# A change to a kernel

A Trainium2 kernel in Tile for eight cores. Each change is traced through the code before it is run; then its result is given, and at the end why.

## The inputs

From the reference program:

~~~python
kernel_name = 'mk_seq_postln_d1_jaxref_r4_1e0df5'
~~~

The reference program's inputs, by name, type and shape, before any split over the cores:

~~~text
L0_attn_x: bfloat16 [16, 1024, 256]
L0_attn_Wi: bfloat16 [256, 256]
L0_attn_bi: bfloat16 [256]
L0_attn_Wg: bfloat16 [256, 256]
L0_attn_bg: bfloat16 [256]
L0_attn_Wo: bfloat16 [256, 256]
L0_attn_bo: bfloat16 [256]
L0_ffn_sim_matrix: bfloat16 [256, 8]
L0_ffn_gates: bfloat16 [8]
L0_ffn_q_proj: bfloat16 [8, 256, 128]
L0_ffn_k_proj: bfloat16 [8, 256, 128]
L0_ffn_v_proj: bfloat16 [8, 256, 128]
L0_ffn_o_proj: bfloat16 [8, 128, 256]
~~~

## The kernel

This version passes the check below.

~~~python
import math
from concourse import mybir, bass
from concourse.libnrt import (
    PhysicalAddress,
    get_dma_mask_from_physical,
    logical_to_physical_core_id,
)
F32 = mybir.dt.float32
BF = mybir.dt.bfloat16
AF = mybir.ActivationFunctionType
ALU = mybir.AluOpType
AX = mybir.AxisListType
NS = 2
NT = 8
C = 256
E = 8
D = 128
GRP = 4
NEG = -1e30
def input_shard_spec():
    return {"L0_attn_x": (("core_a", "core_b", "hbm"), None, None)}
def kernel(tc, ins, outs):
    nc = tc.nc
    out = outs[0]
    x_in = ins["L0_attn_x"]
    with (
        tc.sbuf_pool(name="const", bufs=1) as cp,
        tc.sbuf_pool(name="work", bufs=2) as wp,
        tc.psum_pool(name="ps", bufs=6) as pp,
        tc.psum_pool(name="psm", bufs=2) as pm,
        tc.tile_pool(name="dram", bufs=4, space=bass.MemoryType.DRAM) as dp,
    ):
        _body(tc, nc, ins, x_in, out, cp, wp, pp, pm, dp)
class Streams:
    LAT = 130.0
    HOLD = {"DVE": 300.0, "ACT": 150.0, "POOL": 300.0, "SP": 300.0}
    def __init__(self, slots):
        self.slots = {k: [0.0] * n for k, n in slots.items()}
        self.keys = {}
        self.items = []
        self.free = {}
        self.end = 0.0
        self.cur = None
        self.urgent = None
    def add(self, gen, ready=0.0):
        self.items.append([gen, ready, None])
    def spawn(self, gen):
        self.items.insert(self.items.index(self.cur) + 1, [gen, self.end, None])
    def hold(self, eng):
        if self.urgent not in self.keys:
            return self.HOLD.get(eng, 50.0) * 3
        return self.HOLD.get(eng, 50.0)
    def rel(self, kind, n=1):
        self.slots[kind] += [self.end] * n
    def put(self, key):
        self.keys[key] = self.end
    def spawn_low(self, gen):
        self.items.append([gen, self.end, None])
    def _advance(self, it):
        self.cur = it
        it[2] = next(it[0], None)
        if it[2] is None:
            self.items.remove(it)
    def run(self):
        while self.items:
            best = {}
            for it in list(self.items):
                if it[2] is None:
                    self.end = it[1]
                    self._advance(it)
                while it[2] is not None and it[2][0] == "need" and it[2][1] in self.keys:
                    it[1] = max(it[1], self.keys[it[2][1]])
                    self.end = it[1]
                    self._advance(it)
                if it[2] is None or it[2][0] == "need":
                    continue
                _, eng, dur, acq, lat = it[2]
                t = max(self.free.get(eng, 0.0), it[1])
                if acq is not None:
                    kind, n = acq
                    av = sorted(self.slots[kind])
                    if len(av) < n:
                        continue
                    t = max(t, av[n - 1])
                if eng not in best or eng == "-" and t < best[eng][0] or t < best[eng][0] - self.hold(eng) or t + dur < best[eng][0]:
                    best[eng] = (t, it)
            if not best:
                assert not self.items, "no stream can go on"
                return
            t, it = min(best.values(), key=lambda v: v[0])
            _, eng, dur, acq, lat = it[2]
            if acq is not None:
                kind, n = acq
                self.slots[kind] = sorted(self.slots[kind])[n:]
            if eng != "-":
                self.free[eng] = t + dur
            self.end = it[1] = t + dur + lat
            self._advance(it)
def op(eng, dur, acq=None, lat=Streams.LAT):
    if eng == "-":
        lat = 0.0
    return ("op", eng, dur, acq, lat)
def mm(cols, acq=None, lat=Streams.LAT):
    return op("PE", cols * 0.52, acq, lat)
def need(key):
    return ("need", key)
def _body(tc, nc, ins, x_in, out, cp, wp, pp, pm, dp):
    V, S, G, P = nc.vector, nc.scalar, nc.gpsimd, nc.tensor
    def ps(shape, dt=F32):
        return pp.tile(shape, dt, name="ps")
    ident = cp.tile([128, 128], BF, name="ident")
    G.memset(ident[:], 0.0)
    G.affine_select(out=ident[:], in_=ident[:], compare_op=ALU.not_equal, fill=1.0, base=0,
                    pattern=[[-1, 128]], channel_multiplier=1)
    x_tok = [cp.tile([128, NT, C], BF, name=f"x_tok{s}") for s in range(NS)]
    wnat = {}
    for n in ("Wi", "Wg", "Wo"):
        wnat[n] = cp.tile([128, 2, C], BF, name=f"nat{n}")
    def load_x(s, g):
        nc.sync.dma_start(
            out=x_tok[s][:, g * 4:(g + 1) * 4, :],
            in_=x_in[s, g * 512:(g + 1) * 512, :].rearrange("(i p) c -> p i c", p=128),
        )
    load_x(0, 0)
    sim = cp.tile([128, 2, E], BF, name="sim")
    nc.scalar.dma_start(out=sim[:], in_=ins["L0_ffn_sim_matrix"].rearrange("(k p) e -> p k e", p=128))
    for n in ("Wg", "Wi", "Wo"):
        nc.scalar.dma_start(out=wnat[n][:], in_=ins[f"L0_attn_{n}"].rearrange("(k p) d -> p k d", p=128))
    brow = cp.tile([6, 128], BF, name="brow")
    for j, n in enumerate(("bi", "bg", "bo")):
        nc.sync.dma_start(out=brow[2 * j:2 * j + 2, :], in_=ins[f"L0_attn_{n}"].rearrange("(k p) -> k p", p=128))
    load_x(0, 1)
    bo_pad = cp.tile([128, C], BF, name="bo_pad")
    G.memset(bo_pad[:], 0.0)
    nc.sync.dma_start(out=bo_pad[0:1, :], in_=ins["L0_attn_bo"].rearrange("(o c) -> o c", o=1))
    gt = cp.tile([128, E], BF, name="gt")
    nc.sync.dma_start(out=gt[:], in_=ins["L0_ffn_gates"].rearrange("(o e) -> o e", o=1).to_broadcast([128, E]))
    load_x(1, 0)
    wqkv = cp.tile([128, E, 2, 3, D], BF, name="wqkv")
    o_sb = cp.tile([128, E, C], BF, name="o_sb")
    def load_w(j, n):
        for k in range(2):
            nc.sync.dma_start(
                out=wqkv[:, :, k, j, :],
                in_=ins[f"L0_ffn_{n}_proj"][:, k * 128:(k + 1) * 128, :].rearrange("e p d -> p e d"),
            )
    load_w(0, "q")
    load_x(1, 1)
    load_w(1, "k")
    load_w(2, "v")
    nc.sync.dma_start(out=o_sb[:], in_=ins["L0_ffn_o_proj"].rearrange("e p c -> p e c"))
    zer = cp.tile([128, 128], BF, name="zer")
    V.memset(zer[:], 0.0)
    p_z = ps([128, 512])
    for _ in range(7):
        P.matmul(p_z[:], zer[:], zer[:].unsqueeze(1).to_broadcast([128, 4, 128]), start=True, stop=True)
    warm = cp.tile([128, 1], F32, name="warm")
    V.memset(warm[:], 0.0)
    S.activation(warm[:], warm[:], AF.Tanh)
    ones = cp.tile([128, 128], BF, name="ones")
    V.memset(ones[:], 1.0)
    onesf = cp.tile([128, 128], F32, name="onesf")
    V.memset(onesf[:], 1.0)
    mqk = cp.tile([128, 128], BF, name="mqk")
    V.memset(mqk[:], 0.0)
    tri8 = cp.tile([128, E, E], F32, name="tri8")
    V.memset(tri8[:], 1.0)
    nhalf = cp.tile([128, 8], F32, name="nhalf")
    V.memset(nhalf[:], -0.5)
    phalf = cp.tile([128, 8], F32, name="phalf")
    V.memset(phalf[:], 0.5)
    G.affine_select(out=tri8[:], in_=tri8[:], compare_op=ALU.is_gt, fill=0.0, base=0,
                    pattern=[[1, E], [-1, E]], channel_multiplier=0)
    G.affine_select(out=mqk[:], in_=mqk[:], compare_op=ALU.is_ge, fill=NEG, base=0,
                    pattern=[[-1, 128]], channel_multiplier=1)
    wT = {n: cp.tile([128, 2, C], BF, name=f"T{n}") for n in wnat}
    bcol = cp.tile([128, 6], F32, name="bcol")
    bgh = cp.tile([128, 2], F32, name="bgh")
    sgat = cp.tile([128, E], F32, name="sgat")
    simf = cp.tile([128, 2, E], F32, name="simf")
    sq = cp.tile([128, 2, E], F32, name="sq")
    nrm = cp.tile([128, E], F32, name="nrm")
    sn = cp.tile([128, 2, E], F32, name="sn")
    mean = cp.tile([128, E], F32, name="mean")
    sn16 = cp.tile([128, 2, 2, E], BF, name="sn16")
    gmat = cp.tile([128, 2, E], F32, name="gmat")
    g16 = cp.tile([128, 2, 2, E], BF, name="g16")
    bobc = cp.tile([128, 2, 128], BF, name="bobc")
    cst = cp.tile([128, E], F32, name="cst")
    run = Streams({"ps": 6, "A": 3, "yr": 3, "H": 2, "G0": 2, "G1": 2, "T": 8, "pr": 3, "PT": 3, "aoe": 3, "xm": 2, "mbc": 2, "wbc": 3})
    run.urgent = ("xm", 0, 0, 0)
    rel, put, spawn, spawn_low = run.rel, run.put, run.spawn, run.spawn_low
    def weights():
        def one(n):
            yield mm(512, ("ps", 1))
            p_t = ps([128, 2, C], BF)
            for k in range(2):
                for e in range(2):
                    P.transpose(p_t[:, k, e * 128:(e + 1) * 128], wnat[n][:, e, k * 128:(k + 1) * 128], ident[:])
            yield op("DVE", 335)
            V.tensor_copy(wT[n][:], p_t[:])
            rel("ps")
            put(n)
        def bias():
            yield op("PE", 100, ("ps", 1))
            p_b = ps([128, 6], BF)
            P.transpose(p_b[:], brow[:], ident[:6, :6])
            yield op("DVE", 80)
            V.tensor_copy(bcol[:], p_b[:])
            rel("ps")
            yield op("DVE", 80)
            V.tensor_scalar(bgh[:], bcol[:, 2:4], 0.5, None, op0=ALU.mult)
            put("bias")
        run.add(one("Wg"), 3400)
        run.add(prep(), 3600)
        run.add(stage1(0, 0), 3450)
        run.add(bias(), 3800)
        run.add(one("Wi"), 3900)
        run.add(one("Wo"), 5200)
    def prep():
        yield op("DVE", 80)
        V.tensor_copy(simf[:], sim[:])
        yield op("DVE", 90)
        V.tensor_tensor(sq[:], simf[:], simf[:], ALU.mult)
        yield op("PE", 150, ("ps", 1))
        p_n = ps([128, E])
        for k in range(2):
            P.matmul(p_n[:], onesf[:], sq[:, k, :], start=k == 0, stop=k == 1)
        yield op("DVE", 80)
        V.tensor_copy(nrm[:], p_n[:])
        rel("ps")
        yield op("POOL", 1620)
        G.tensor_tensor(nrm[:], nrm[:], phalf[:], ALU.pow)
        yield op("DVE", 80)
        V.tensor_scalar(nrm[:], nrm[:], 1e-12, None, op0=ALU.max)
        yield op("DVE", 120)
        V.reciprocal(nrm[:], nrm[:])
        yield op("DVE", 90)
        V.tensor_tensor(sn[:], simf[:], nrm[:].unsqueeze(1).to_broadcast([128, 2, E]), ALU.mult)
        yield op("PE", 150, ("ps", 1))
        p_m = ps([128, E])
        for k in range(2):
            P.matmul(p_m[:], onesf[:], sn[:, k, :], start=k == 0, stop=k == 1)
        yield op("DVE", 80)
        V.tensor_scalar(mean[:], p_m[:], 1.0 / C, None, op0=ALU.mult)
        rel("ps")
        yield op("DVE", 90)
        V.tensor_tensor(sn[:], sn[:], mean[:].unsqueeze(1).to_broadcast([128, 2, E]), ALU.subtract)
        yield op("DVE", 90)
        V.tensor_copy(sn16[:, :, 0, :], sn[:])
        yield op("DVE", 90)
        V.tensor_tensor(sn16[:, :, 1, :], sn[:], sn16[:, :, 0, :], ALU.subtract)
        yield need("bias")
        yield op("DVE", 330)
        for k in range(2):
            V.tensor_scalar(bobc[:, k, :], ones[:], bcol[:, 4 + k:5 + k], None, op0=ALU.mult)
        yield op("PE", 400, ("ps", 1))
        p_g = ps([128, 3, 2, E])
        for hh in range(2):
            for k in range(2):
                P.matmul(p_g[:, hh], wnat["Wo"][:, k, hh * 128:(hh + 1) * 128], sn16[:, k, :, :], start=k == 0, stop=k == 1)
        for k in range(2):
            P.matmul(p_g[:, 2], bobc[:, k, :], sn16[:, k, :, :], start=k == 0, stop=k == 1)
        yield op("DVE", 160)
        V.tensor_copy(gmat[:], p_g[:, 0:2, 0, :])
        V.tensor_copy(cst[:], p_g[:, 2, 0, :])
        yield op("DVE", 170)
        V.tensor_tensor(gmat[:], gmat[:], p_g[:, 0:2, 1, :], ALU.add)
        V.tensor_tensor(cst[:], cst[:], p_g[:, 2, 1, :], ALU.add)
        rel("ps")
        yield op("DVE", 80)
        V.tensor_copy(g16[:, :, 0, :], gmat[:])
        yield op("DVE", 90)
        V.tensor_tensor(g16[:, :, 1, :], gmat[:], g16[:, :, 0, :], ALU.subtract)
        put("prep")
        yield op("ACT", 100)
        S.activation(sgat[:], gt[:], AF.Tanh, scale=0.5)
        yield op("DVE", 80)
        V.tensor_scalar(sgat[:], sgat[:], 0.5, 0.5, op0=ALU.mult, op1=ALU.add)
        put("sgat")
    x1 = [cp.tile([128, NT, C], BF, name=f"x1_{s}") for s in range(NS)]
    qT = [cp.tile([128, 1024], BF, name=f"qT{s}") for s in range(NS)]
    kT = [cp.tile([128, 1024], BF, name=f"kT{s}") for s in range(NS)]
    vv = [cp.tile([128, NT, D], BF, name=f"vv{s}") for s in range(NS)]
    VMIN = 1e-24 * 1e-5 / C
    scale = 1.0 / math.sqrt(D)
    carry = [cp.tile([128, 2], F32, name=f"carry{s}") for s in range(NS)]
    m_bc = {}
    w_bc = {}
    xm_t = {}
    def stage1(s, g):
        yield op("-", 0, ("A", 1))
        yield op("-", 0, ("H", 1))
        yield mm(1024, ("ps", 1))
        p_t = ps([128, 2, 512], BF)
        xT = wp.tile([128, 2, 512], BF, name="xT")
        for k in range(2):
            for i in range(4):
                P.transpose(p_t[:, k, i * 128:(i + 1) * 128], x_tok[s][:, g * 4 + i, k * 128:(k + 1) * 128], ident[:])
        yield op("ACT", 480)
        S.copy(xT[:, 0, :], p_t[:, 0, :])
        yield op("ACT", 480)
        S.copy(xT[:, 1, :], p_t[:, 1, :])
        rel("ps")
        first = (s, g) == (0, 0)
        hF = wp.tile([128, 2, 512], F32, name="hF")
        hB = wp.tile([128, 2, 512], BF, name="hB")
        hL = wp.tile([128, 2, 512], BF, name="hL")
        pu = {}
        def inp(e):
            yield need("Wi")
            yield mm(1024, ("ps", 1))
            p_u = ps([128, 512])
            for k in range(2):
                P.matmul(p_u[:], wT["Wi"][:, k, e * 128:(e + 1) * 128], xT[:, k, :], start=k == 0, stop=k == 1)
            pu[e] = p_u
            put(("u", s, g, e))
        def gate(e):
            yield op("-", 0, (f"G{e}", 1))
            om = wp.tile([128, 512], F32, name=f"om{e}")
            th = wp.tile([128, 512], F32, name=f"th{e}")
            yield need("Wg")
            yield need("bias")
            yield mm(1024, ("ps", 1))
            p_g = ps([128, 512])
            for k in range(2):
                P.matmul(p_g[:], wT["Wg"][:, k, e * 128:(e + 1) * 128], xT[:, k, :], start=k == 0, stop=k == 1)
            yield op("ACT", 570)
            S.activation(th[:], p_g[:], AF.Tanh, bias=bgh[:, e:e + 1], scale=0.5)
            rel("ps")
            yield need(("u", s, g, e))
            p_u = pu[e]
            yield op("POOL", 577)
            G.tensor_scalar(om[:], th[:], -0.5, 0.5, op0=ALU.mult, op1=ALU.add)
            if first:
                yield op("DVE", 663)
                V.scalar_tensor_tensor(om[:], p_u[:], bcol[:, e:e + 1], om[:], op0=ALU.add, op1=ALU.mult)
            else:
                ub = wp.tile([128, 512], F32, name="ub", bufs=1)
                yield op("ACT", 560)
                S.activation(ub[:], p_u[:], AF.Identity, bias=bcol[:, e:e + 1])
                yield op("POOL", 1110)
                G.tensor_tensor(om[:], ub[:], om[:], ALU.mult)
            rel("ps")
            yield op("DVE" if first else "POOL", 335 if first else 577, lat=0)
            (V if first else G).tensor_scalar(th[:], th[:], 0.5, 0.5, op0=ALU.mult, op1=ALU.add)
            if g == 1:
                yield need(("h", s, 0, e))
            yield op("DVE", 1120)
            init = 0.0 if g == 0 else carry[s][:, e:e + 1]
            V.tensor_tensor_scan(hF[:, e, :], th[:], om[:], init, ALU.mult, ALU.add)
            rel(f"G{e}")
            put(("hs", s, g, e))
            if g == 0:
                yield op("POOL", 95)
                G.tensor_copy(carry[s][:, e:e + 1], hF[:, e, 511:512])
            put(("h", s, g, e))
            yield op("ACT", 520)
            S.copy(hB[:, e, :], hF[:, e, :])
            put(("hB", s, g, e))
            if e == 0 or not first:
                yield op("POOL", 1105)
                G.tensor_tensor(hL[:, e, :], hF[:, e, :], hB[:, e, :], ALU.subtract)
            else:
                yield op("DVE", 620)
                V.tensor_tensor(hL[:, e, :], hF[:, e, :], hB[:, e, :], ALU.subtract)
            put(("hL", s, g, e))
        spawn(inp(1))
        spawn(inp(0))
        spawn(gate(1))
        spawn(gate(0))
        yield need(("hs", s, g, 0))
        yield mm(2048, ("ps", 2))
        ys = []
        for j in range(2):
            p_y = ps([128, 2, C])
            ys.append(p_y)
            P.matmul(p_y[:], ones[:], bo_pad[:].unsqueeze(1).to_broadcast([128, 2, C]), start=True, stop=False)
            P.matmul(p_y[:], ident[:], x_tok[s][:, g * 4 + 2 * j:g * 4 + 2 * j + 2, :], start=False, stop=False)
            if j == 0:
                yield op("PE", 0)
        mv = wp.tile([128, 4, 2], F32, name="mv1", bufs=3)
        st = wp.tile([128, 4, 6], F32, name="st1", bufs=3)
        for k in range(2):
            yield need(("hB", s, g, k))
            if k == 0:
                yield need("Wo")
            yield mm(1024)
            for i in range(4):
                P.matmul(ys[i // 2][:, i % 2, :], hB[:, k, i * 128:(i + 1) * 128], wT["Wo"][:, k, :],
                         start=False, stop=k == 1 and i % 2 == 1)
        def logits():
            yield need("prep")
            yield need(("hL", s, g, 0))
            yield need(("hL", s, g, 1))
            yield op("PE", 900, ("ps", 1))
            p_l = ps([128, 4, 2, E])
            for i in range(4):
                tt = slice(i * 128, (i + 1) * 128)
                for k in range(2):
                    P.matmul(p_l[:, i, :, :], xT[:, k, tt], sn16[:, k, :, :], start=k == 0, stop=False)
                for k in range(2):
                    P.matmul(p_l[:, i, :, :], hB[:, k, tt], g16[:, k, :, :], start=False, stop=False)
                for k in range(2):
                    P.matmul(p_l[:, i, 0, :], hL[:, k, tt], g16[:, k, 0, :], start=False, stop=k == 1)
            L = wp.tile([128, 4, E], F32, name="L", bufs=3)
            yield op("DVE", 100)
            V.tensor_tensor(L[:], p_l[:, :, 1, :], cst[:].unsqueeze(1).to_broadcast([128, 4, E]), ALU.add)
            yield op("DVE", 100)
            V.tensor_tensor(L[:], p_l[:, :, 0, :], L[:], ALU.add)
            rel("ps")
            rel("H")
            Ls[s, g] = L
            put(("L", s, g))
        spawn(logits())
        for i in range(4):
            yield op("DVE", 331, lat=130 if i == 3 else 0)
            V.bn_stats(st[:, i, :], ys[i // 2][:, i % 2, :])
        yield op("DVE", 300)
        for i in range(4):
            V.bn_aggr(mv[:, i, :], st[:, i, :])
        sv = wp.tile([128, 4], F32, name="sv", bufs=3)
        yield op("POOL", 1130)
        G.tensor_scalar(sv[:], mv[:, :, 1], VMIN, None, op0=ALU.max)
        G.tensor_tensor(sv[:], sv[:], nhalf[:, :4], ALU.pow)
        def norm():
            rstd = wp.tile([128, 4], F32, name="rstd", bufs=3)
            nmr = wp.tile([128, 4], F32, name="nmr", bufs=3)
            yield op("POOL", 1320)
            G.tensor_scalar(rstd[:], mv[:, :, 1], 1e-5, None, op0=ALU.add)
            G.tensor_scalar(nmr[:], mv[:, :, 0], -1.0, None, op0=ALU.mult)
            G.tensor_tensor(rstd[:], rstd[:], nhalf[:, :4], ALU.pow)
            G.tensor_tensor(nmr[:], nmr[:], rstd[:], ALU.mult)
            for i in range(4):
                yield op("ACT", 451)
                S.activation(x1[s][:, g * 4 + i, :], ys[i // 2][:, i % 2, :], AF.Identity,
                             bias=nmr[:, i:i + 1], scale=rstd[:, i:i + 1])
                if i % 2:
                    rel("ps")
            put(("x1", s, g))
        spawn(norm())
        yield need(("L", s, g))
        yield need("sgat")
        L = Ls[s, g]
        yield op("DVE", 110)
        V.scalar_tensor_tensor(L[:], L[:], 1.0 / math.sqrt(C), sv[:].unsqueeze(2).to_broadcast([128, 4, E]),
                               op0=ALU.mult, op1=ALU.mult)
        yield op("DVE", 110)
        V.tensor_tensor(L[:], L[:], sgat[:].unsqueeze(1).to_broadcast([128, 4, E]), ALU.subtract)
        df = wp.tile([128, 4, E, E], F32, name="df", bufs=1)
        eq = wp.tile([128, 4, E, E], F32, name="eq", bufs=1)
        rank = wp.tile([128, 4, E], F32, name="rank")
        m0 = wp.tile([128, 4, E], F32, name="m0")
        cnt = wp.tile([128, 4], F32, name="cnt")
        two = wp.tile([128, 4], F32, name="two")
        mask = wp.tile([128, E, 4], BF, name="mask", bufs=3)
        mask_ie = mask[:].rearrange("p e i -> p i e")
        yield op("DVE", 420)
        V.tensor_tensor(df[:], L[:].unsqueeze(2).to_broadcast([128, 4, E, E]),
                        L[:].unsqueeze(3).to_broadcast([128, 4, E, E]), ALU.subtract)
        V.tensor_scalar(m0[:], L[:], 0.0, None, op0=ALU.is_gt)
        yield op("DVE", 1500)
        V.scalar_tensor_tensor(eq[:], df[:], 0.0, tri8[:].unsqueeze(1).to_broadcast([128, 4, E, E]),
                               op0=ALU.is_equal, op1=ALU.mult)
        V.tensor_reduce(cnt[:], m0[:], AX.X, ALU.add)
        V.scalar_tensor_tensor(eq[:], df[:], 0.0, eq[:], op0=ALU.is_gt, op1=ALU.add)
        V.tensor_scalar(two[:], cnt[:], 0.0, 2.0, op0=ALU.is_equal, op1=ALU.mult)
        V.tensor_reduce(rank[:], eq[:], AX.X, ALU.add)
        V.tensor_tensor(cnt[:], cnt[:], two[:], ALU.add)
        yield op("DVE", 110)
        V.tensor_tensor(mask_ie, rank[:], cnt[:].unsqueeze(2).to_broadcast([128, 4, E]), ALU.is_lt)
        masks[s, g] = mask
        put(("mask", s, g))
        if (s, g) != (0, 0):
            m_bc[s, g] = yield from spread(mask, "m", 2, ("mbc", 1))
            put(("bc", s, g))
        def weigh():
            rl = wp.tile([128, 4, E], F32, name="rl")
            mx = wp.tile([128, 4], F32, name="mx")
            ex = wp.tile([128, 4, E], F32, name="ex")
            sm = wp.tile([128, 4], F32, name="sm")
            wgt = wp.tile([128, E, 4], BF, name="wgt")
            yield op("DVE", 100)
            V.tensor_scalar(rl[:], L[:], 0.0, None, op0=ALU.max)
            yield op("DVE", 100)
            V.tensor_reduce(mx[:], rl[:], AX.X, ALU.max)
            yield op("DVE", 100)
            V.tensor_tensor(rl[:], rl[:], mx[:].unsqueeze(2).to_broadcast([128, 4, E]), ALU.subtract)
            yield op("ACT", 120)
            S.activation(ex[:], rl[:], AF.Exp)
            yield op("DVE", 100)
            V.tensor_tensor(ex[:], ex[:], mask_ie, ALU.mult)
            yield op("DVE", 100)
            V.tensor_reduce(sm[:], ex[:], AX.X, ALU.add)
            yield op("DVE", 100)
            V.reciprocal(sm[:], sm[:])
            yield op("DVE", 100)
            V.tensor_tensor(wgt[:].rearrange("p e i -> p i e"), ex[:],
                            sm[:].unsqueeze(2).to_broadcast([128, 4, E]), ALU.mult)
            w_bc[s, g] = yield from spread(wgt, "w", 3, ("wbc", 1))
            put(("w", s, g))
            rel("A")
        spawn(weigh())
    def spread(t, name, bufs, acq):
        yield op("PE", 150, ("ps", 1))
        p_m = ps([32, 128], BF)
        P.transpose(p_m[:], t[:].rearrange("p e i -> p (e i)"), ident[:])
        rows = wp.tile([32, 128], BF, name=f"rows_{name}")
        yield op("DVE", 131)
        V.tensor_copy(rows[:], p_m[:])
        rel("ps")
        scr = dp.tile([32, 128], BF, name=f"scr_{name}")
        yield op("SP", 600, lat=2600)
        nc.sync.dma_start(out=scr[:], in_=rows[:])
        yield op("SP", 600, acq, lat=1000)
        bc = wp.tile([128, E, 512], BF, name=f"bc_{name}", bufs=bufs)
        for h in range(2):
            if h:
                yield op("SP", 600, lat=3000)
            nc.sync.dma_start(out=bc[:, h * 4:(h + 1) * 4, :].rearrange("p e t -> p (e t)"),
                              in_=scr[h * 16:(h + 1) * 16, :].rearrange("(o r) t -> o (r t)", o=1).to_broadcast([128, E * 256]))
        return bc
    def masked(s, g):
        yield need(("x1", s, g))
        yield op("-", 0, ("xm", 1))
        yield mm(1024, ("ps", 1))
        p_t = ps([128, 2, 512], BF)
        x1T = wp.tile([128, 2, 512], BF, name="x1T", bufs=1)
        for k in range(2):
            for i in range(4):
                P.transpose(p_t[:, k, i * 128:(i + 1) * 128], x1[s][:, g * 4 + i, k * 128:(k + 1) * 128], ident[:])
        yield op("ACT", 480)
        S.copy(x1T[:, 0, :], p_t[:, 0, :])
        yield op("ACT", 480)
        S.copy(x1T[:, 1, :], p_t[:, 1, :])
        rel("ps")
        xm = wp.tile([128, E, 2, 512], BF, name="xm")
        xm_t[s, g] = xm
        if (s, g) == (0, 0):
            yield need(("mask", s, g))
            yield op("-", 0, ("mbc", 1))
            bc = wp.tile([128, E, 512], BF, name="bc_m")
            mask = masks[s, g]
            def one(e):
                yield mm(512, ("ps", 1))
                p_b = ps([128, 512])
                for i in range(4):
                    P.matmul(p_b[:, i * 128:(i + 1) * 128], mask[:, e, i:i + 1].to_broadcast([128, 128]), ident[:],
                             start=True, stop=True)
                yield op("ACT", 480)
                S.copy(bc[:, e, :], p_b[:])
                rel("ps")
                yield op("DVE", 602)
                V.tensor_tensor(xm[:, e, :, :], x1T[:], bc[:, e, :].unsqueeze(1).to_broadcast([128, 2, 512]), ALU.mult)
                put(("xm", s, g, e))
                if e == E - 1:
                    rel("mbc")
            for e in reversed(range(E)):
                spawn(one(e))
        else:
            yield need(("bc", s, g))
            def part(es, eng, dur, t):
                for e in es:
                    yield op(eng, dur, lat=0)
                    t.tensor_tensor(xm[:, e, :, :], x1T[:], m_bc[s, g][:, e, :].unsqueeze(1).to_broadcast([128, 2, 512]), ALU.mult)
                    put(("xm", s, g, e))
                put(("xmd", s, g, eng))
            spawn(part((0, 1, 2, 4, 5, 6), "DVE", 602, V))
            spawn(part((3, 7), "POOL", 2200, G))
            yield need(("xmd", s, g, "POOL"))
            yield need(("xmd", s, g, "DVE"))
            yield op("-", 0)
            rel("mbc")
    def moe():
        for s in range(NS):
            for g in range(2):
                yield need(("xm", s, g, 0))
                xm = xm_t[s, g]
                for j, dst in ((0, qT), (1, kT)):
                    p_q = pm.tile([128, 512], F32, name="psm")
                    for e in range(E):
                        yield need(("xm", s, g, e))
                        for k in range(2):
                            yield mm(512, lat=0)
                            P.matmul(p_q[:], wqkv[:, e, k, j, :], xm[:, e, k, :], start=e + k == 0, stop=e + k == E)
                    run.end += Streams.LAT
                    spawn(evac(dst[s][:, g * 512:(g + 1) * 512], p_q[:], ("qk", s, g, j), scale if j == 0 else 1.0))
                p_v = pm.tile([128, 4, D], F32, name="psm")
                for i in range(4):
                    for e in range(E):
                        if e % 2 == 0:
                            yield mm(512, lat=0)
                        for k in range(2):
                            P.matmul(p_v[:, i, :], xm[:, e, k, i * 128:(i + 1) * 128], wqkv[:, e, k, 2, :],
                                     start=e + k == 0, stop=e + k == E)
                rel("xm")
                run.end += Streams.LAT
                spawn(evac(vv[s][:, g * 4:(g + 1) * 4, :], p_v[:], ("moe", s, g)))
    def evac(dst, src, key=None, mul=1.0):
        yield op("ACT", 480)
        S.activation(dst, src, AF.Copy, scale=mul)
        if key is not None:
            put(key)
    def attn_tile(c, s, qi, i_c):
        yield need(("qk", s, qi // 4, 0))
        yield need(("qk", s, qi // 4, 1))
        yield op("-", 0, ("T", 1))
        if i_c == 0:
            ots[c] = wp.tile([128, chunks[c][2], C], BF, name=f"ot{chunks[c][2]}", bufs=2 if chunks[c][2] > 1 else 4)
        ot_dst = ots[c][:, i_c, :]
        nk = qi + 1
        nb = (nk + 3) // 4
        i = qi % 4
        yield op("-", 0, ("pr", 1))
        pr = wp.tile([128, 1024], BF, name="pr", bufs=3)
        yield mm(nk * 128 + 128, ("ps", nb))
        rm = wp.tile([128, 2], F32, name="rm", bufs=8)
        pss = []
        for b in range(nb):
            n = min(4, nk - 4 * b) * 128
            p_s = ps([128, 512])
            last = b == nb - 1
            P.matmul(p_s[:, :n], qT[s][:, qi * 128:(qi + 1) * 128], kT[s][:, b * 512:b * 512 + n], start=True, stop=not last)
            if last:
                P.matmul(p_s[:, n - 128:n], ident[:], mqk[:], start=False, stop=True)
            pss.append((p_s, n))
        for b, (p_s, n) in enumerate(pss):
            yield op("DVE", 65 + 1.04 * n)
            V.tensor_reduce(rm[:, b:b + 1], p_s[:, :n], AX.X, ALU.max, negate=True)
        if nb == 2:
            yield op("DVE", 70)
            V.tensor_tensor(rm[:, 0:1], rm[:, 0:1], rm[:, 1:2], ALU.min)
        rs = wp.tile([128, 2], F32, name="rs", bufs=8)
        for b, (p_s, n) in enumerate(pss):
            yield op("ACT", 200 + 0.83 * n)
            S.activation(pr[:, b * 512:b * 512 + n], p_s[:, :n], AF.Exp, bias=rm[:, 0:1],
                         accum_out=rs[:, b:b + 1])
            rel("ps")
        dg = wp.tile([128, 128], BF, name="dg", bufs=8)
        if nb == 2:
            yield op("DVE", 70)
            V.tensor_tensor(rs[:, 0:1], rs[:, 0:1], rs[:, 1:2], ALU.add)
        yield op("DVE", 75)
        V.reciprocal(rs[:, 0:1], rs[:, 0:1])
        yield op("POOL", 210)
        G.tensor_scalar(dg[:], ident[:], rs[:, 0:1], None, op0=ALU.mult)
        yield op("-", 0, ("PT", 1))
        PT = wp.tile([128, NT, 128], BF, name="PT", bufs=3)
        pts = []
        for b in range(nb):
            n = min(4, nk - 4 * b)
            yield mm(n * 128, ("ps", 1))
            p_t = ps([128, 4, 128])
            for j in range(n):
                kb = 4 * b + j
                P.matmul(p_t[:, j, :], pr[:, kb * 128:(kb + 1) * 128], dg[:], start=True, stop=True)
            pts.append((p_t, n))
            if b == 1 and s == 1:
                yield op("DVE", 65 + 133 * n)
                V.tensor_copy(PT[:, 4 * b:4 * b + n, :], p_t[:, :n, :])
            else:
                yield op("ACT", 50 + 106 * n, lat=130 if b == nb - 1 else 0)
                S.copy(PT[:, 4 * b:4 * b + n, :], p_t[:, :n, :])
            rel("ps")
        rel("pr")
        yield need(("moe", s, qi // 4))
        yield mm(nk * 128, ("ps", 1))
        p_o = ps([128, 128])
        for kb in range(nk):
            P.matmul(p_o[:], vv[s][:, kb, :], PT[:, kb, :], start=kb == 0, stop=kb == nk - 1)
        rel("PT")
        ao = wp.tile([128, 128], BF, name="ao", bufs=8)
        yield op("ACT", 160)
        S.copy(ao[:], p_o[:])
        rel("ps")
        yield need(("w", s, qi // 4))
        wb = w_bc[s, qi // 4]
        late = s == 1 and qi < 4
        if late:
            if not arena:
                yield op("-", 0, ("mbc", 1))
                arena.append(wp.tile([128, E, 512], BF, name="bc_m"))
            aoe = arena[0][:, :, qi * 128:(qi + 1) * 128]
        else:
            yield op("-", 0, ("aoe", 1))
            aoe = wp.tile([128, E, 128], BF, name="aoe", bufs=3)
        yield op("DVE", 600)
        V.tensor_tensor(aoe[:] if not late else aoe, ao[:].unsqueeze(1).to_broadcast([128, E, 128]),
                        wb[:, :, i * 128:(i + 1) * 128], ALU.mult)
        (spawn_low if late else spawn)(attn_out(c, s, qi, ot_dst, aoe, late))
    def attn_out(c, s, qi, ot_dst, aoe, late):
        pe_res = s == 1
        yield mm(4 * 256, ("ps", 1), 0)
        y = ps([128, C])
        for e in range(E):
            if e == 4:
                yield mm(5 * 256 if pe_res else 4 * 256)
            P.matmul(y[:], aoe[:, e, :], o_sb[:, e, :], start=e == 0, stop=pe_res is False and e == E - 1)
        if pe_res:
            P.matmul(y[:], ident[:], x1[s][:, qi, :], start=False, stop=True)
        if not late:
            rel("aoe")
        if pe_res:
            yr = y
        else:
            yield op("DVE", 331, ("yr", 1))
            yr = wp.tile([128, C], F32, name="yr", bufs=3)
            V.tensor_tensor(yr[:], y[:], x1[s][:, qi, :], ALU.add)
            rel("ps")
        st = wp.tile([128, 6], F32, name="st2", bufs=8)
        yield op("DVE", 331)
        V.bn_stats(st[:], yr[:])
        mv = wp.tile([128, 2], F32, name="mv2", bufs=8)
        yield op("DVE", 75)
        V.bn_aggr(mv[:], st[:])
        rstd = wp.tile([128, 1], F32, name="rstd2", bufs=8)
        nmr = wp.tile([128, 1], F32, name="nmr2", bufs=8)
        yield op("POOL", 900)
        G.tensor_scalar(rstd[:], mv[:, 1:2], 1e-5, None, op0=ALU.add)
        G.tensor_tensor(rstd[:], rstd[:], nhalf[:, :1], ALU.pow)
        G.tensor_scalar(nmr[:], mv[:, 0:1], rstd[:], -1.0, op0=ALU.mult, op1=ALU.mult)
        yield op("ACT", 451)
        S.activation(ot_dst, yr[:], AF.Identity, bias=nmr[:], scale=rstd[:])
        rel("ps" if pe_res else "yr")
        rel("T")
        wleft[s, qi // 4] -= 1
        if wleft[s, qi // 4] == 0:
            rel("wbc")
        left[c] -= 1
        if left[c] == 0:
            yield op("POOL", 700)
            finish_chunk(c)
    arena = []
    ots = {}
    wleft = {(s, g): 4 for s in range(NS) for g in range(2)}
    Ls = {}
    masks = {}
    pid = nc.sync.partition_id()
    chunks = [(0, 0, 4), (0, 4, 4), (1, 0, 2), (1, 2, 2), (1, 4, 1), (1, 5, 1), (1, 6, 1), (1, 7, 1)]
    recv = [nc.dram_tensor(f"recv{c}", [128, 7, n, C], BF) for c, (_, _, n) in enumerate(chunks)]
    with tc.collective(replica_groups=[list(range(8))], shared_outs=[r[:] for r in recv], sems=len(chunks)) as cc:
        def collect(c, i):
            s, t0, n = chunks[c]
            nc.sync.dma_start(
                out=out[:, (t0 + i) * 128:(t0 + i + 1) * 128, :].rearrange("(r s) p c -> p s r c", s=2)[:, s, 1:, :],
                in_=recv[c][:, :, i, :], cond=pid == 0)
        def send(c, ot):
            for arm in tc.SwitchCoreId([mybir.EngineType.Pool], n=256):
                par = arm.node_id_4 & 1
                rank = arm.logical % 8
                zero = logical_to_physical_core_id(arm.logical - rank, par, trn_type="TRN2")
                if rank == 0:
                    if c == 0:
                        cc.wait_entry_barrier(synchronizes=[])
                else:
                    pa = PhysicalAddress.from_phys(zero)
                    cc.remote_dma(recv[c][:, rank - 1, :, :], ot[:], remote_sem=cc.sems[c],
                                  pid=pa.pnc, routing_id=pa.rid,
                                  dma_engine_mask=get_dma_mask_from_physical(arm.pa.phys, zero))
        def receive(c):
            yield op("POOL", 400)
            for arm in tc.SwitchCoreId([mybir.EngineType.Pool], n=256):
                par = arm.node_id_4 & 1
                rank = arm.logical % 8
                base = arm.logical - rank
                if rank == 0:
                    zero = logical_to_physical_core_id(base, par, trn_type="TRN2")
                    n = 0
                    for r in range(1, 8):
                        src = logical_to_physical_core_id(base + r, par, trn_type="TRN2")
                        n += bin(get_dma_mask_from_physical(src, zero)).count("1")
                    cc.wait_inc(cc.sems[c], n, acquire=[recv[c][:]])
            for i in range(chunks[c][2]):
                yield op("SP", 600)
                collect(c, i)
        def finish_chunk(c):
            s, t0, n = chunks[c]
            nc.scalar.dma_start(
                out=out[s, t0 * 128:(t0 + n) * 128, :].rearrange("(i p) c -> p i c", p=128), in_=ots[c][:])
            send(c, ots[c])
            run.end += 7000.0 if c < 2 else 4000.0
            spawn_low(receive(c))
        left = [n for _, _, n in chunks]
        weights()
        run.add(masked(0, 0))
        run.add(stage1(0, 1), 7500)
        run.add(masked(0, 1))
        run.add(stage1(1, 0), 8500)
        run.add(masked(1, 0))
        run.add(stage1(1, 1), 10500)
        run.add(masked(1, 1))
        for c in (0, 1, 4, 5, 6, 7, 2, 3):
            for i in range(chunks[c][2]):
                run.add(attn_tile(c, chunks[c][0], chunks[c][1] + i, i))
        run.add(moe())
        with tc.manual_schedule():
            run.run()
~~~

## The check

Each version is built for the chip and then run in the instruction-level simulator with its race detector on. The run must end, and the outputs must be finite and agree with the reference within bounds. A version can fail by a data race, a semaphore race, a deadlock, NaN or inf, wrong values, a read of memory that it has not written, or a refusal by the build. The simulator fills memory that was never written with NaN and refuses most reads of bytes that still belong to an earlier tile. Tile gives a tile its slot at its first write; tiles of one tag take their slots in the order in which the code first writes them, while other ready work may be reordered; a deadlock over slots is found when the kernel is built. The race detector takes semaphore waits and drains, with what follows from them, as order. Queue order serves between TensorE's matmuls and transposes, except in the row-tile case below; on another engine it does not order a compute instruction's write after an earlier compute instruction's read, whatever the distance. It also counts as data races, when nothing orders them, two engines on one PSUM bank and 32-partition quadrant, reads included; two matmuls from different row tiles of one tiling mode into one bank and quadrant; and two Pool instructions in which different Q7 cores both read or both write the same 16 partitions, the cores being counted from each operand's start partition. A wait on an engine's compute instruction covers its earlier compute instructions. Most reads of SBUF or PSUM bytes last written under another tensor's name are refused, padding included.

## Change 1, to the kernel above

~~~diff
--- before.py
+++ after.py
@@ -211,9 +211,10 @@
             yield op("DVE", 80)
             V.tensor_scalar(bgh[:], bcol[:, 2:4], 0.5, None, op0=ALU.mult)
             put("bias")
-        run.add(one("Wg"), 3400)
-        run.add(prep(), 3600)
-        run.add(stage1(0, 0), 3450)
+        run.add(one("Wg"), 3700)
+        run.add(masked(0, 0))
+        run.add(stage1(0, 0), 3750)
+        run.add(prep(), 2900)
         run.add(bias(), 3800)
         run.add(one("Wi"), 3900)
         run.add(one("Wo"), 5200)
@@ -237,6 +238,7 @@
         V.reciprocal(nrm[:], nrm[:])
         yield op("DVE", 90)
         V.tensor_tensor(sn[:], simf[:], nrm[:].unsqueeze(1).to_broadcast([128, 2, E]), ALU.mult)
+        yield need(("u", 0, 0, 1))
         yield op("PE", 150, ("ps", 1))
         p_m = ps([128, E])
         for k in range(2):
@@ -358,12 +360,8 @@
             yield op("ACT", 520)
             S.copy(hB[:, e, :], hF[:, e, :])
             put(("hB", s, g, e))
-            if e == 0 or not first:
-                yield op("POOL", 1105)
-                G.tensor_tensor(hL[:, e, :], hF[:, e, :], hB[:, e, :], ALU.subtract)
-            else:
-                yield op("DVE", 620)
-                V.tensor_tensor(hL[:, e, :], hF[:, e, :], hB[:, e, :], ALU.subtract)
+            yield op("POOL", 1105)
+            G.tensor_tensor(hL[:, e, :], hF[:, e, :], hB[:, e, :], ALU.subtract)
             put(("hL", s, g, e))
         spawn(inp(1))
         spawn(inp(0))
@@ -419,18 +417,18 @@
         yield op("DVE", 300)
         for i in range(4):
             V.bn_aggr(mv[:, i, :], st[:, i, :])
-        sv = wp.tile([128, 4], F32, name="sv", bufs=3)
-        yield op("POOL", 1130)
-        G.tensor_scalar(sv[:], mv[:, :, 1], VMIN, None, op0=ALU.max)
-        G.tensor_tensor(sv[:], sv[:], nhalf[:, :4], ALU.pow)
+        sr = wp.tile([128, 2, 4], F32, name="sr", bufs=3)
+        nmr = wp.tile([128, 4], F32, name="nmr", bufs=3)
+        sv, rstd = sr[:, 0, :], sr[:, 1, :]
+        yield op("DVE", 71, lat=0)
+        V.tensor_scalar(sv, mv[:, :, 1], VMIN, None, op0=ALU.max)
+        yield op("DVE", 71)
+        V.tensor_scalar(rstd, mv[:, :, 1], 1e-5, None, op0=ALU.add)
+        yield op("POOL", 1620)
+        G.tensor_tensor(sr[:].rearrange("p a i -> p (a i)"), sr[:].rearrange("p a i -> p (a i)"), nhalf[:], ALU.pow)
         def norm():
-            rstd = wp.tile([128, 4], F32, name="rstd", bufs=3)
-            nmr = wp.tile([128, 4], F32, name="nmr", bufs=3)
-            yield op("POOL", 1320)
-            G.tensor_scalar(rstd[:], mv[:, :, 1], 1e-5, None, op0=ALU.add)
-            G.tensor_scalar(nmr[:], mv[:, :, 0], -1.0, None, op0=ALU.mult)
-            G.tensor_tensor(rstd[:], rstd[:], nhalf[:, :4], ALU.pow)
-            G.tensor_tensor(nmr[:], nmr[:], rstd[:], ALU.mult)
+            yield op("DVE", 71)
+            V.scalar_tensor_tensor(nmr[:], mv[:, :, 0], -1.0, rstd, op0=ALU.mult, op1=ALU.mult)
             for i in range(4):
                 yield op("ACT", 451)
                 S.activation(x1[s][:, g * 4 + i, :], ys[i // 2][:, i % 2, :], AF.Identity,
@@ -443,7 +441,7 @@
         yield need("sgat")
         L = Ls[s, g]
         yield op("DVE", 110)
-        V.scalar_tensor_tensor(L[:], L[:], 1.0 / math.sqrt(C), sv[:].unsqueeze(2).to_broadcast([128, 4, E]),
+        V.scalar_tensor_tensor(L[:], L[:], 1.0 / math.sqrt(C), sv.unsqueeze(2).to_broadcast([128, 4, E]),
                                op0=ALU.mult, op1=ALU.mult)
         yield op("DVE", 110)
         V.tensor_tensor(L[:], L[:], sgat[:].unsqueeze(1).to_broadcast([128, 4, E]), ALU.subtract)
@@ -471,6 +469,31 @@
         V.tensor_tensor(mask_ie, rank[:], cnt[:].unsqueeze(2).to_broadcast([128, 4, E]), ALU.is_lt)
         masks[s, g] = mask
         put(("mask", s, g))
+        if first:
+            bc = wp.tile([128, E, 512], BF, name="bc_m")
+            run.slots["mbc"] = run.slots["mbc"][1:]
+            def one(e):
+                yield mm(512, ("ps", 1))
+                p_b = ps([128, 512])
+                for i in range(4):
+                    P.matmul(p_b[:, i * 128:(i + 1) * 128], mask[:, e, i:i + 1].to_broadcast([128, 128]), ident[:],
+                             start=True, stop=True)
+                if e in (1, 4):
+                    yield op("DVE", 598)
+                    V.tensor_copy(bc[:, e, :], p_b[:])
+                else:
+                    yield op("ACT", 480)
+                    S.copy(bc[:, e, :], p_b[:])
+                rel("ps")
+                yield need(("x1T", s, g))
+                yield op("DVE", 602)
+                xm = xm_t[s, g]
+                V.tensor_tensor(xm[:, e, :, :], x1Ts[0][:], bc[:, e, :].unsqueeze(1).to_broadcast([128, 2, 512]), ALU.mult)
+                put(("xm", s, g, e))
+                if e == E - 1:
+                    rel("mbc")
+            for e in reversed(range(E)):
+                spawn(one(e))
         if (s, g) != (0, 0):
             m_bc[s, g] = yield from spread(mask, "m", 2, ("mbc", 1))
             put(("bc", s, g))
@@ -536,27 +559,9 @@
         rel("ps")
         xm = wp.tile([128, E, 2, 512], BF, name="xm")
         xm_t[s, g] = xm
+        put(("x1T", s, g))
         if (s, g) == (0, 0):
-            yield need(("mask", s, g))
-            yield op("-", 0, ("mbc", 1))
-            bc = wp.tile([128, E, 512], BF, name="bc_m")
-            mask = masks[s, g]
-            def one(e):
-                yield mm(512, ("ps", 1))
-                p_b = ps([128, 512])
-                for i in range(4):
-                    P.matmul(p_b[:, i * 128:(i + 1) * 128], mask[:, e, i:i + 1].to_broadcast([128, 128]), ident[:],
-                             start=True, stop=True)
-                yield op("ACT", 480)
-                S.copy(bc[:, e, :], p_b[:])
-                rel("ps")
-                yield op("DVE", 602)
-                V.tensor_tensor(xm[:, e, :, :], x1T[:], bc[:, e, :].unsqueeze(1).to_broadcast([128, 2, 512]), ALU.mult)
-                put(("xm", s, g, e))
-                if e == E - 1:
-                    rel("mbc")
-            for e in reversed(range(E)):
-                spawn(one(e))
+            x1Ts.append(x1T)
         else:
             yield need(("bc", s, g))
             def part(es, eng, dur, t):
@@ -604,6 +609,8 @@
     def attn_tile(c, s, qi, i_c):
         yield need(("qk", s, qi // 4, 0))
         yield need(("qk", s, qi // 4, 1))
+        if s == 0:
+            yield ("op", "-", 0, None, 1500.0)
         yield op("-", 0, ("T", 1))
         if i_c == 0:
             ots[c] = wp.tile([128, chunks[c][2], C], BF, name=f"ot{chunks[c][2]}", bufs=2 if chunks[c][2] > 1 else 4)
@@ -731,6 +738,7 @@
             yield op("POOL", 700)
             finish_chunk(c)
     arena = []
+    x1Ts = []
     ots = {}
     wleft = {(s, g): 4 for s in range(NS) for g in range(2)}
     Ls = {}
@@ -782,7 +790,6 @@
             spawn_low(receive(c))
         left = [n for _, _, n in chunks]
         weights()
-        run.add(masked(0, 0))
         run.add(stage1(0, 1), 7500)
         run.add(masked(0, 1))
         run.add(stage1(1, 0), 8500)
~~~

### Trace

1. The hunks in order.
 - The `weights()` list is reordered: `masked(0, 0)` comes before `stage1(0, 0)`, and ready times change.
 - `prep` gains `need(("u", 0, 0, 1))` before its second PE operation, which takes a `ps` bank.
 - `hL` for e=1 of the first group moves from DVE to Pool.
 - `sv` and `rstd` become halves of one `sr` [128,2,4] F32 tile (bufs=3). The floors move to DVE, one Pool `pow` covers 8 columns, and `nmr` moves to DVE.
 - `sv[:]` becomes `sv` in the L scaling.
 - The mask broadcast for (0,0) moves into `stage1`. It touches tag `bc_m`, the `mbc` count, `ps` banks and `xm`; e=1 and e=4 are copied by DVE.
 - `masked` puts `("x1T", s, g)` and appends to `x1Ts`; its old broadcast block goes.
 - `attn_tile` with s=0 gets a 1500 delay. `x1Ts = []` is added and the later `run.add(masked(0, 0))` is removed.

2. Can the list order starve anything? `masked(0, 0)` opens with `need(("x1", s, g))`, put by `norm()` of stage1(0,0), and it holds no slot while waiting. It is added once and removed once, so xm is not computed twice.

3. Does `need(("u", 0, 0, 1))` close a loop? The key is put by `inp(1)`, which needs `Wi`, xT and one `ps` bank. `one("Wi")` depends on nothing in `prep`. `prep` has already done `rel("ps")` for `p_n`, so it holds no bank. In the other direction, `logits` needs `prep`, but stage1 holds `ys` only until `norm()`, which waits for hB, `Wo` and the pow and not for the logits. With H=2, only two stages can hold xT before the logits of (0,0). Banks therefore return to `prep`. No loop.

4. `sr` operands. `sr[:].rearrange("p a i -> p (a i)")` is [128,8] and contiguous; `nhalf` is [128,8], set to -0.5 by a memset. Both halves are written first, columns 0..3 by `V.tensor_scalar(sv, ..., VMIN, ...)` and columns 4..7 by the `1e-5` add. The Pool instruction is SBUF only, starts at partition 0 on each operand, and works in place element by element. VMIN is 1e-29/256, about 3.9e-32, a normal fp32 number. The values match the old ones: max(var,VMIN)^-0.5 and (var+1e-5)^-0.5; `nmr` is (mean·-1)·rstd.

5. Are `sv` and `rstd` usable as views? `rstd[:, i:i + 1]` slices a view. The unchanged `aoe = arena[0][:, :, ...]` followed by `aoe[:, e, :]` uses the same operation. `sv.unsqueeze(2).to_broadcast([128, 4, E])` has a [128,4] base. `scalar_tensor_tensor` takes mv with stride 2 and rstd with stride 1, both from partition 0, so the two SBUF inputs start in one quadrant.

6. `sr` and `nmr` have 3 buffers for 4 stages. Stage1(1,1) starts only after an `A` slot returns, which `weigh()` gives after the rows of an earlier stage. The first stage's readers do not depend on (1,1). Likely closed.

7. The new broadcast, e=0. PE writes `p_b` (one bank), ACT copies it to `bc[:, 0, :]`, and `rel("ps")` follows that copy. Then `need(("x1T", 0, 0))`, and DVE multiplies into `xm[:, 0]`. At e=4, DVE does the PSUM read: an fp32 read into bf16 SBUF is legal. At e=7, ACT copies, DVE multiplies and `rel("mbc")` runs. No `p_b` is held while x1T is awaited, so six banks cannot jam on it. Each `p_b` is its own bank tile, so a DVE copy and an ACT copy of different e whose `p_b` tiles are live at the same time touch different banks.

8. Names. `xm_t[s, g] = xm` precedes `put(("x1T", s, g))`. The append to `x1Ts` follows the put but has no yield between, so `x1Ts[0]` exists before `one` can resume. The list is created before `run.run()`. `mask`, `bc`, `s` and `g` are locals of that stage1 generator and are not rebound.

9. The `mbc` count. It starts as [0.0, 0.0]; `[1:]` leaves one, and `rel("mbc")` restores it. If (0,1) had taken one already, the slice would remove the other. `bc_m` has two buffers by the pool default, matching `bufs=2` in `spread`. It is written first by (0,0), then by (0,1). The third user must wait for the first buffer's eight DVE reads, none of which wait on it.

10. x1T has `bufs=1`. Can `masked(0, 1)` write it before the readers of (0,0)? The `one(e)` items sit behind stage1(0,0), above stage1(0,1), and the hold favours them on DVE. Rough model times put mask(0,0) near 17 µs and eight multiplies done near 23 µs. x1(0,1) still needs its scans, bn_stats, pow and four activations, so it is later. The bc copies the multiplies depend on are on ACT before that write, except those of e=1 and e=4, which are on DVE. No cycle shows.

11. Does extra Pool work close a cycle through `ub` (bufs=1)? The cycle would need ACT order ub(e0), ub(e1), hB(0,0,1) with Pool order hL(0,0,1) before the e0 multiply, because ub(e1) waits for that multiply. By the model: scan1 of (0,0) ends near 12.6 µs, hB1 is at 12.9, and hL1 on Pool at 13.6–14.7. For (0,1), om0 is on Pool at 12.8 and ub(e0) at 13.5 on ACT; om1 is passed over for hL1. The ub(e1) instruction is emitted after om1, so it comes after hB1 on ACT. The cycle does not form here. The pow depends on hB1, also earlier on ACT. Later stages keep the Pool instructions of `gate`, with only shifted times; these are not traced exactly.

12. hL e=1 on Pool: the operands are SBUF fp32 and bf16 at partition 0, each core on its own 16 partitions. `logits` still needs both hL keys.

13. `("op", "-", 0, None, 1500.0)` has the five fields `run` unpacks. All four tiles of a chunk get the same delay, and a tie keeps list order, so i_c=0 still creates `ots[c]` first. T=8 covers the eight s=0 tiles, and the s=1 keys come much later.

14. Weighing: values are equal up to rounding, and each new read has a prior writer. The riskiest new access is the DVE read of `x1Ts[0]` against the single x1T slot, closed by `need(("x1T", s, g))` and the priority of the `one(e)` items. What remains is a residual chance of a slot cycle from shifted order. The version is expected to pass.

Verdict before the run: it passes the check (chance of passing: 83 in 100).

### Result

The version deadlocked.

~~~text
concourse.bass_interp.DeadlockException: Deadlock detected!
Tile x1T_938 (needed by I-958, InstTensorCopy from kernel.py::556) is waiting for a slot of tag 'x1T' (without tag= or offset=, a tile's tag is its name) of pool 'work' (bufs=1); all of that tag's slots are held by x1T_770.
If the tiles on a line above must be live at the same time, raise bufs= for their tag or give some of them another tag.
Core 0, ins I-962, InstTensorCopy from kernel.py::558 deadlocked waiting for instruction I-958, InstTensorCopy from kernel.py::556 to start in instruction I-962
Core 0, ins I-973, InstActivation from kernel.py::513 deadlocked waiting for instruction I-962, InstTensorCopy from kernel.py::558 to start in instruction I-973
Core 0, ins I-978, InstActivation from kernel.py::643 deadlocked waiting for instruction I-973, InstActivation from kernel.py::513 to start in instruction I-978
Core 0, ins I-980, InstTensorTensor from kernel.py::515 deadlocked waiting for instruction I-973, InstActivation from kernel.py::513 to complete in instruction I-980
Core 0, ins I-981, InstTensorReduce from kernel.py::517 deadlocked waiting for instruction I-980, InstTensorTensor from kernel.py::515 to complete in instruction I-981
Core 0, ins I-982, InstActivation from kernel.py::643 deadlocked waiting for instruction I-978, InstActivation from kernel.py::643 to start in instruction I-982
Core 0, ins I-985, InstReciprocal from kernel.py::519 deadlocked waiting for instruction I-981, InstTensorReduce from kernel.py::517 to complete in instruction I-985
Core 0, ins I-986, InstReciprocal from kernel.py::651 deadlocked waiting for instruction I-978, InstActivation from kernel.py::643 to complete in instruction I-986
Core 0, ins I-986, InstReciprocal from kernel.py::651 deadlocked waiting for instruction I-985, InstReciprocal from kernel.py::519 to start in instruction I-986
Core 0, ins I-988, InstTensorTensor from kernel.py::521 deadlocked waiting for in
~~~

## Trying a fix

The copy of line 556, I-958, writes x1T_938 while x1T_770 holds the only `x1T` slot. `masked` counts `xm` (2) but never `x1T`, so only modelled times order that copy behind the old tile's multiplies. I-978 (line 643) is an attention exponential: after the last (0,0) multiply, `moe` needs 18 matmuls before it, then an evacuation, score matmuls and a reduction, more than fit between 958 and 978. The holder is therefore likely (0,1) and the waiter (1,0), admitted when `moe` released `xm`; the multiplies likely follow I-980 on DVE. The reordered `weights()` list and changed durations likely moved them; the message is cut. A repair can release a counted `x1T` after all eight multiplies are issued. Releasing `mbc` at e=7 alone is the same slip.

~~~diff
--- before.py
+++ after.py
@@ -188,5 +188,5 @@
     bobc = cp.tile([128, 2, 128], BF, name="bobc")
     cst = cp.tile([128, E], F32, name="cst")
-    run = Streams({"ps": 6, "A": 3, "yr": 3, "H": 2, "G0": 2, "G1": 2, "T": 8, "pr": 3, "PT": 3, "aoe": 3, "xm": 2, "mbc": 2, "wbc": 3})
+    run = Streams({"ps": 6, "A": 3, "yr": 3, "H": 2, "G0": 2, "G1": 2, "T": 8, "pr": 3, "PT": 3, "aoe": 3, "xm": 2, "x1T": 1, "mbc": 2, "wbc": 3})
     run.urgent = ("xm", 0, 0, 0)
     rel, put, spawn, spawn_low = run.rel, run.put, run.spawn, run.spawn_low
@@ -491,6 +491,4 @@
                 V.tensor_tensor(xm[:, e, :, :], x1Ts[0][:], bc[:, e, :].unsqueeze(1).to_broadcast([128, 2, 512]), ALU.mult)
                 put(("xm", s, g, e))
-                if e == E - 1:
-                    rel("mbc")
             for e in reversed(range(E)):
                 spawn(one(e))
@@ -547,4 +545,5 @@
         yield need(("x1", s, g))
         yield op("-", 0, ("xm", 1))
+        yield op("-", 0, ("x1T", 1))
         yield mm(1024, ("ps", 1))
         p_t = ps([128, 2, 512], BF)
@@ -563,4 +562,9 @@
         if (s, g) == (0, 0):
             x1Ts.append(x1T)
+            for e in range(E):
+                yield need(("xm", s, g, e))
+            yield op("-", 0)
+            rel("mbc")
+            rel("x1T")
         else:
             yield need(("bc", s, g))
@@ -577,4 +581,5 @@
             yield op("-", 0)
             rel("mbc")
+            rel("x1T")
     def moe():
         for s in range(NS):
~~~

The second x1T write is now issued only after every multiply that reads the first, so its wait points backwards in all queues. A waiting `masked` holds `xm` but no `ps` bank, and the x1T holder needs neither from it, so the count closes no loop. SBUF use is unchanged. The issue order shifts, and uncounted one-buffer tags such as `ub`, `df` and `eq` could show a second cycle; that is the main risk. Chance of passing: 77 in 100.

The patched version passed the check.

The run confirms that counting `x1T`, together with the moved `rel("mbc")`, removes the deadlock; it does not show which pair of groups met, a guess at left-out lines, and the patched version was not run on a chip. The patch cures the fault for the check. It gives up transposing the next group before the old multiplies are issued. The moved `rel("mbc")` was not tested alone, and `ub`, `df` and `eq`, each with `bufs=1`, remain uncounted.

## Why change 1 failed

The deciding rule is the one the message states: with `bufs=1`, a tag's next tile cannot be written until the holder is released, which takes all of the holder's readers. A reader emitted behind that write on an in-order engine, or behind something that waits for it, closes a loop. `Streams` had no `x1T` count before the change either; only the modelled times kept the multiplies ahead of the next write.

On a chip. The build stops while the instructions are being ordered, so no program exists and nothing reaches a chip.

The trace in hindsight. Step 10 asked the right question about `bufs=1` but tested only (0,0) against (0,1), with rough times ("near 23 µs"), and ended "No cycle shows". The pairs (0,1) to (1,0) and (1,0) to (1,1) were never visited. There the readers wait at `need(("bc", s, g))` for a DMA round trip, and two run on Pool at 2200 each, while the next writer, once its own `x1` is in, passes `yield op("-", 0, ("xm", 1))` when the moe pass two groups earlier ends: moe(0,0) for (1,0), moe(0,1) for (1,1). With `xm` at 2 and `x1T` at one buffer, the printed counts already disagree.

Step 14 then named this slot as the riskiest access and closed it with `need(("x1T", s, g))` and the priority of the `one(e)` items. That key orders readers after their own tile's write and says nothing about the next tile's write, and the `one(e)` items exist only for (0,0).

Steps 7 and 9 accepted the `rel("mbc")` at e=7 as the return of that slot without asking whether e=7 is the last multiply. The eight `one(e)` items are separate; their list order favours e=7 as the last but does not force it. The patched version waits in `masked(0, 0)` for all eight `xm` keys before it releases `mbc` and `x1T`; whether the early release would have bitten was not run.

To carry over. When a retiming change runs under a scheduler that counts slots by hand, check each tag it does not count: for every tile and the later one that takes its slot, find the line that makes sure no reader of the old tile is emitted behind the new tile's first write, or behind something that waits for it. Emitting all the old readers before that write is the plain way to make sure. A gate counted at 2 (`xm`) does not protect a tile with one buffer.
